# Outer chunk schedule with one more iteration unrolled ahead of the loop, and the per-engine semaphore wait helpers

A Trainium2 kernel in raw Bass, reviewed for correctness before it was run.

## The reference

~~~python
import numpy as np
import jax
import jax.numpy as jnp
def _softmax(x, axis=-1):
    return jax.nn.softmax(x, axis=axis)
def _gelu(x):
    return jax.nn.gelu(x, approximate=True)
def _silu(x):
    return jax.nn.silu(x)
def _sigmoid(x):
    return jax.nn.sigmoid(x)
def _layernorm(x, axis=-1, eps=1e-05):
    m = jnp.mean(x, axis=axis, keepdims=True)
    v = jnp.var(x, axis=axis, keepdims=True)
    return (x - m) / jnp.sqrt(v + eps)
def _scatter_add(tgt, idx, src, axis=0):
    return tgt.at[idx].add(src)
def _segment_sum(src, seg, n):
    return jax.ops.segment_sum(src, seg, n)
kernel_name = 'mk_recurrent_d2_jaxref_r8_3df33e'
def setup_inputs(seed: int=0):
    np.random.seed(seed)
    _w = jnp.asarray
    def _L0_attn_setup():
        import jax, jax.numpy as jnp
        import numpy as np
        N_HEAD = 16
        key = jax.random.key(seed)
        k1, k2, k3, k4, k5 = jax.random.split(key, 5)
        B, T, C = (8, 256, 128)
        hs = C // N_HEAD
        return {'ids': jax.random.normal(k1, (B, T, C), dtype=jnp.float32), 'qkv_w': jax.random.normal(k2, (3 * hs, C), dtype=jnp.float32) * C ** (-0.5), 'qkv_b': jax.random.normal(k3, (3 * hs,), dtype=jnp.float32) * 0.02, 'proj_w': jax.random.normal(k4, (C, C), dtype=jnp.float32) * C ** (-0.5), 'proj_b': jax.random.normal(k5, (C,), dtype=jnp.float32) * 0.02}
    _L0_attn_in = _L0_attn_setup()
    def _L0_ffn_setup():
        import jax, jax.numpy as jnp
        import numpy as np
        D_MODEL = 128
        HIDDEN = 128
        NUM_EXPERTS = 8
        TOP_K = 2
        key = jax.random.key(seed)
        ks = jax.random.split(key, 10)
        s = 0.02
        return {'x': jax.random.normal(ks[0], (2, 256, D_MODEL), dtype=jnp.float32), 'gate_w': jax.random.normal(ks[1], (NUM_EXPERTS, D_MODEL), dtype=jnp.float32) * s, 'up_w': jax.random.normal(ks[2], (NUM_EXPERTS, D_MODEL, HIDDEN), dtype=jnp.float32) * s, 'up_b': jnp.zeros((NUM_EXPERTS, HIDDEN), dtype=jnp.float32), 'down_w': jax.random.normal(ks[3], (NUM_EXPERTS, HIDDEN, D_MODEL), dtype=jnp.float32) * s, 'down_b': jnp.zeros((NUM_EXPERTS, D_MODEL), dtype=jnp.float32), 'sh_up_w': jax.random.normal(ks[4], (D_MODEL, HIDDEN), dtype=jnp.float32) * s, 'sh_up_b': jnp.zeros((HIDDEN,), dtype=jnp.float32), 'sh_down_w': jax.random.normal(ks[5], (HIDDEN, D_MODEL), dtype=jnp.float32) * s, 'sh_down_b': jnp.zeros((D_MODEL,), dtype=jnp.float32)}
    _L0_ffn_in = _L0_ffn_setup()
    def _L1_attn_setup():
        import jax, jax.numpy as jnp
        import numpy as np
        N_HEAD = 16
        key = jax.random.key(seed)
        ks = jax.random.split(key, 10)
        C = 128
        B, T = (4, 1024)
        s = 1.0 / np.sqrt(C)
        return {'x': jax.random.normal(ks[0], (B, T, C), dtype=jnp.float32), 'Wq': jax.random.normal(ks[1], (C, C), dtype=jnp.float32) * s, 'bq': jax.random.normal(ks[2], (C,), dtype=jnp.float32) * s, 'Wk': jax.random.normal(ks[3], (C, C), dtype=jnp.float32) * s, 'bk': jax.random.normal(ks[4], (C,), dtype=jnp.float32) * s, 'Wv': jax.random.normal(ks[5], (C, C), dtype=jnp.float32) * s, 'bv': jax.random.normal(ks[6], (C,), dtype=jnp.float32) * s, 'Wp': jax.random.normal(ks[7], (C, C), dtype=jnp.float32) * s, 'bp': jax.random.normal(ks[8], (C,), dtype=jnp.float32) * s}
    _L1_attn_in = _L1_attn_setup()
    def _L1_ffn_setup():
        import jax, jax.numpy as jnp
        import numpy as np
        B, S, H, E = (8, 512, 128, 8)
        TEMPERATURE = 1.0
        key = jax.random.key(seed)
        ks = jax.random.split(key, 7)
        s_h = 1.0 / np.sqrt(H).astype(np.float32)
        s_h2 = 1.0 / np.sqrt(H // 2).astype(np.float32)
        return {'hidden_states': jax.random.normal(ks[0], (B, S, H), jnp.float32), 'W1': jax.random.normal(ks[1], (H, H // 2), jnp.float32) * s_h, 'b1': jnp.zeros((H // 2,), jnp.float32), 'W2': jax.random.normal(ks[2], (H // 2, E), jnp.float32) * s_h2, 'b2': jnp.zeros((E,), jnp.float32), 'expert_W': jax.random.normal(ks[3], (E, H, H), jnp.float32) * s_h, 'expert_b': jax.random.normal(ks[4], (E, H), jnp.float32)}
    _L1_ffn_in = _L1_ffn_setup()
    _d = {'L0_attn_ids': _L0_attn_in['ids'], 'L0_attn_qkv_w': _L0_attn_in['qkv_w'], 'L0_attn_qkv_b': _L0_attn_in['qkv_b'], 'L0_attn_proj_w': _L0_attn_in['proj_w'], 'L0_attn_proj_b': _L0_attn_in['proj_b'], 'L0_ffn_gate_w': _L0_ffn_in['gate_w'], 'L0_ffn_up_w': _L0_ffn_in['up_w'], 'L0_ffn_up_b': _L0_ffn_in['up_b'], 'L0_ffn_down_w': _L0_ffn_in['down_w'], 'L0_ffn_down_b': _L0_ffn_in['down_b'], 'L0_ffn_sh_up_w': _L0_ffn_in['sh_up_w'], 'L0_ffn_sh_up_b': _L0_ffn_in['sh_up_b'], 'L0_ffn_sh_down_w': _L0_ffn_in['sh_down_w'], 'L0_ffn_sh_down_b': _L0_ffn_in['sh_down_b'], 'L1_attn_Wq': _L1_attn_in['Wq'], 'L1_attn_bq': _L1_attn_in['bq'], 'L1_attn_Wk': _L1_attn_in['Wk'], 'L1_attn_bk': _L1_attn_in['bk'], 'L1_attn_Wv': _L1_attn_in['Wv'], 'L1_attn_bv': _L1_attn_in['bv'], 'L1_attn_Wp': _L1_attn_in['Wp'], 'L1_attn_bp': _L1_attn_in['bp'], 'L1_ffn_W1': _L1_ffn_in['W1'], 'L1_ffn_b1': _L1_ffn_in['b1'], 'L1_ffn_W2': _L1_ffn_in['W2'], 'L1_ffn_b2': _L1_ffn_in['b2'], 'L1_ffn_expert_W': _L1_ffn_in['expert_W'], 'L1_ffn_expert_b': _L1_ffn_in['expert_b']}
    _x0 = _d['L0_attn_ids']
    _d['L0_attn_ids'] = jax.random.normal(jax.random.fold_in(jax.random.key(seed), 1), (8, 512, 128), dtype=_x0.dtype)
    del _x0
    return _d
def reference(L0_attn_ids, L0_attn_qkv_w, L0_attn_qkv_b, L0_attn_proj_w, L0_attn_proj_b, L0_ffn_gate_w, L0_ffn_up_w, L0_ffn_up_b, L0_ffn_down_w, L0_ffn_down_b, L0_ffn_sh_up_w, L0_ffn_sh_up_b, L0_ffn_sh_down_w, L0_ffn_sh_down_b, L1_attn_Wq, L1_attn_bq, L1_attn_Wk, L1_attn_bk, L1_attn_Wv, L1_attn_bv, L1_attn_Wp, L1_attn_bp, L1_ffn_W1, L1_ffn_b1, L1_ffn_W2, L1_ffn_b2, L1_ffn_expert_W, L1_ffn_expert_b):
    def _L0_attn_ref(ids, qkv_w, qkv_b, proj_w, proj_b):
        import jax, jax.numpy as jnp
        import numpy as np
        N_HEAD = 16
        B, T, C = ids.shape
        hs = qkv_w.shape[0] // 3
        qkv = ids @ qkv_w.T + qkv_b
        q, k, v = jnp.split(qkv, 3, axis=-1)
        wei = jnp.einsum('btd,bsd->bts', q, k)
        tril = jnp.tril(jnp.ones((T, T), dtype=bool))
        wei = jnp.where(tril, wei, jnp.float32(0.0))
        out_h = jnp.einsum('bts,bsd->btd', wei, v)
        out = jnp.tile(out_h, (1, 1, N_HEAD))
        return out @ proj_w.T + proj_b
    def _L0_ffn_ref(x, gate_w, up_w, up_b, down_w, down_b, sh_up_w, sh_up_b, sh_down_w, sh_down_b):
        import jax, jax.numpy as jnp
        import numpy as np
        D_MODEL = 128
        HIDDEN = 128
        NUM_EXPERTS = 8
        TOP_K = 2
        b, s, d = x.shape
        xf = x.reshape(-1, d)
        shared = jax.nn.silu(x @ sh_up_w + sh_up_b) @ sh_down_w + sh_down_b
        logits = xf @ gate_w.T
        scores = jax.nn.softmax(logits, axis=-1)
        topk_w, topk_i = jax.lax.top_k(scores, TOP_K)
        topk_w = topk_w / (topk_w.sum(axis=-1, keepdims=True) + 1e-20)
        comb = (jax.nn.one_hot(topk_i, NUM_EXPERTS, dtype=xf.dtype) * topk_w[..., None]).sum(axis=1)
        h = jnp.einsum('nd,edh->neh', xf, up_w) + up_b
        h = jax.nn.silu(h)
        ye = jnp.einsum('neh,ehd->ned', h, down_w) + down_b
        y = jnp.einsum('ned,ne->nd', ye, comb).reshape(b, s, d)
        return y + shared
    def _L1_attn_ref(x, Wq, bq, Wk, bk, Wv, bv, Wp, bp):
        import jax, jax.numpy as jnp
        import numpy as np
        N_HEAD = 16
        B, T, C = x.shape
        H = N_HEAD
        d = C // H
        def proj_heads(W, b):
            h = x @ W.T + b
            return h.reshape(B, T, H, d).transpose(0, 2, 1, 3)
        q = proj_heads(Wq, bq)
        k = proj_heads(Wk, bk)
        v = proj_heads(Wv, bv)
        q = jax.nn.softmax(q, axis=-1)
        k = jax.nn.softmax(k, axis=-1)
        k_sum = k.sum(axis=-2, keepdims=True)
        D_inv = 1.0 / (q * k_sum).sum(axis=-1, keepdims=True)
        context = jnp.einsum('bhnd,bhnv->bhdv', k, v)
        out = jnp.einsum('bhqd,bhdv->bhqv', q, context)
        out = out * D_inv + q
        out = out.transpose(0, 2, 1, 3).reshape(B, T, C)
        return out @ Wp.T + bp
    def _L1_ffn_ref(hidden_states, W1, b1, W2, b2, expert_W, expert_b):
        import jax, jax.numpy as jnp
        import numpy as np
        B, S, H, E = (8, 512, 128, 8)
        TEMPERATURE = 1.0
        h = jax.nn.relu(jnp.einsum('bsh,hf->bsf', hidden_states, W1) + b1)
        logits = jnp.einsum('bsf,fe->bse', h, W2) + b2
        probs = jax.nn.softmax(logits / TEMPERATURE, axis=-1)
        sel = jnp.argmax(probs, axis=-1)
        out = jnp.zeros_like(hidden_states)
        for e in range(E):
            mask = (sel == e)[..., None].astype(hidden_states.dtype)
            xe = hidden_states * mask
            ye = jnp.einsum('bsh,hd->bsd', xe, expert_W[e]) + expert_b[e]
            out = out + ye * mask
        return out
    x = L0_attn_ids
    xn = _layernorm(x, axis=-1)
    s = _L0_attn_ref(xn, L0_attn_qkv_w, L0_attn_qkv_b, L0_attn_proj_w, L0_attn_proj_b)
    g = _silu(_L0_ffn_ref(xn, L0_ffn_gate_w, L0_ffn_up_w, L0_ffn_up_b, L0_ffn_down_w, L0_ffn_down_b, L0_ffn_sh_up_w, L0_ffn_sh_up_b, L0_ffn_sh_down_w, L0_ffn_sh_down_b))
    x = x + s * g
    xn = _layernorm(x, axis=-1)
    s = _L1_attn_ref(xn, L1_attn_Wq, L1_attn_bq, L1_attn_Wk, L1_attn_bk, L1_attn_Wv, L1_attn_bv, L1_attn_Wp, L1_attn_bp)
    g = _silu(_L1_ffn_ref(xn, L1_ffn_W1, L1_ffn_b1, L1_ffn_W2, L1_ffn_b2, L1_ffn_expert_W, L1_ffn_expert_b))
    x = x + s * g
    return x
_drawn_inputs = setup_inputs
def setup_inputs(seed=0):
    import zlib
    import numpy as np
    out = dict(_drawn_inputs(seed))
    spreads = {'L0_ffn_up_b': (0.0, 0.1),
     'L0_ffn_down_b': (0.0, 0.1),
     'L0_ffn_sh_up_b': (0.0, 0.1),
     'L0_ffn_sh_down_b': (0.0, 0.1),
     'L1_ffn_b1': (0.0, 0.8),
     'L1_ffn_b2': (0.0, 0.728)}
    factors = {'L0_attn_proj_b': 200.0,
     'L1_attn_Wq': 3.107,
     'L1_attn_bq': 30.649,
     'L1_attn_Wk': 5.339,
     'L1_attn_bk': 64.0,
     'L1_attn_bv': 4.993,
     'L1_attn_bp': 4.728}
    for name, (base, spread) in spreads.items():
        noise = np.random.default_rng([zlib.crc32(name.encode()), seed]).standard_normal(out[name].shape)
        drawn = base * np.exp(spread * noise) if base else spread * noise
        out[name] = jnp.asarray(drawn.astype(out[name].dtype))
    for name, factor in factors.items():
        out[name] = (out[name] * factor).astype(out[name].dtype)
    return out
~~~

## The kernel before

This version passed the check below.

Parts that the change does not touch are left out, as marked.

~~~python
from contextlib import ExitStack
import numpy as np
import concourse.bass as bass
from concourse import mybir
ALU = mybir.AluOpType
ACT = mybir.ActivationFunctionType
AX_X = mybir.AxisListType.X
F32 = mybir.dt.float32
FR = mybir.dt.float32r
U32 = mybir.dt.uint32
P = 128
C = 128
B, T = 8, 512
NT = T // P
E = 8
EX = E + 1
HS = 8
NH = C // HS
F1 = C // 2
EPS = 1e-5
TINY = 1e-20
Q_ROW, K_ROW, V_ROW, G_ROW = 0, 32, 64, 96
PR = G_ROW + E
KVG = PR - K_ROW
K_COL, V_COL, G_COL = 0, V_ROW - K_ROW, G_ROW - K_ROW
C_ID, C_TRI, C_BLK, C_IND, C_FOLD, C_IOTA, C_M2, C_M24, C_ONE = 0, 128, 256, 384, 400, 408, 416, 417, 418
C_SEL = 546
NCONST = C_SEL + E * C
V_UP, V_PR, V_PROJ, V_SHD, V_B1 = 0, EX, EX + 1, EX + 2, EX + 3
NVEC = EX + 4
R_QKV, R_EXP, R_PROJ = 0, 3 * C, 3 * C + E * C
NROW = R_PROJ + NT * C
def build_program(nc, x, consts, w_pr, w_up, w_dn, w_pj, b_dn, vecs, rows, w_qkv, w_ex, w_p1, w_r1, w_r2, out):
    with ExitStack() as ctx:
        def sb(name, shape, dt=F32):
            return ctx.enter_context(nc.sbuf_tensor(name, shape, dt))
        def sem(name):
            return ctx.enter_context(nc.semaphore(name))
# ... lines 39 to 62 left out
        prj, kT = sb("prj", [PR, T]), sb("kT", [HS, T])
        kvg = sb("kvg", [P, NT, KVG])
        wm = sb("wm", [P, T])
        st_sum = sb("st_sum", [HS, (NT - 1) * HS])
        ohT = sb("ohT", [HS, T])
        sTb = sb("sTb", [P, T])
        top8, topi = sb("top8", [P, NT, E]), sb("topi", [P, NT, E], U32)
        topf = sb("topf", [P, NT, 2])
        lsh, esh = sb("lsh", [P, NT, E]), sb("esh", [P, NT, E])
        onehot = sb("onehot", [P, NT, 2, E])
        tot, e12, den, rden = sb("tot", [P, NT]), sb("e12", [P, NT]), sb("den", [P, NT]), sb("rden", [P, NT])
        w12 = sb("w12", [P, NT, 2])
        ohw = sb("ohw", [P, NT, 2, E])
        comb = sb("comb", [P, NT, E])
        comb3 = sb("comb3", [P, NT, 3 * E], FR)
        combT = sb("combT", [3 * E, T], FR)
        act_s = [sb(f"act_s{i}", [P, T]) for i in range(2)]
        act_c = [sb(f"act_c{i}", [P, T]) for i in range(2)]
        act_h = [sb(f"act_h{i}", [P, T], FR) for i in range(4)]
        act_l = [sb(f"act_l{i}", [P, T], FR) for i in range(4)]
        g0T, pT = sb("g0T", [P, T]), sb("pT", [P, T])
        st1, mv1, ve1, rs1 = sb("st1", [P, NT, 6]), sb("mv1", [P, NT, 2]), sb("ve1", [P, NT]), sb("rs1", [P, NT])
        xn1 = sb("xn1", [P, NT, C])
        xh1, xl1 = sb("xh1", [P, T], FR), sb("xl1", [P, T], FR)
        qk_max = sb("qk_max", [P, NT, 2 * NH])
        qk = sb("qk", [P, NT, 2 * C])
        vv = sb("vv", [P, NT, C + 1])
        qk_sum, qk_rs = sb("qk_sum", [P, NT * 2 * NH]), sb("qk_rs", [P, NT * 2 * NH])
        ctxn = sb("ctxn", [P, C + NH])
        qT = sb("qT", [P, T])
        dinv = sb("dinv", [P, NT, NH])
        att = sb("att", [P, NT, C])
        attT = sb("attT", [P, T])
        hT = sb("hT", [F1 + 1, T])
        top8b, topib = sb("top8b", [P, NT, E]), sb("topib", [P, NT, E], U32)
        topfb = sb("topfb", [P, NT])
        mask = sb("mask", [P, NT, E])
        prod = [sb(f"prod{i}", [P, 2, NT, C]) for i in range(2)]
        sum4 = [sb(f"sum4{i}", [P, NT, C]) for i in range(2)]
        sum2 = [sb(f"sum2{i}", [P, 2, C]) for i in range(2)]
        sel1 = sb("sel1", [P, NT, C])
        g1, sg = sb("g1", [P, NT, C]), sb("sg", [P, NT, C])
        ps = [ctx.enter_context(nc.psum_tensor(f"bank{i}", [P, 512], F32)) for i in range(8)]
        UP = ps[0:2]
        CB, Y = ps[2], ps[3]
        Z0, Z1, Z2, Z3 = ps[4:8]
        ident = cst[:, C_ID:C_ID + P]
        tri = cst[:, C_TRI:C_TRI + P]
        ones2 = cst[0:2, C_ONE:C_ONE + P]
        S = {}
        for name in (
            "dve_passed pool_passed early_in late_in x0_in x_in out_done "
            "w_split fold_done consts_ready memset_ready "
            "bn0 stats0 ve0 rstd0 xn0 xT0 xh0 xl0 prj0 prj_sb kvg_ps kvg_sb wei wm stp st_sb oh_ps oh_sb sT_ps sT_sb "
            "top8 topi topf lsh esh onehot tot e12 den rden w12 ohw comb combh comb3 combT_ps combT "
            "up silu cbc scaled act_h act_l down g0 pT pTT x1 "
            "bn1 stats1 ve1 rstd1 xn1 xT1 xh1 xl1 qkv v_sb qk_max qk_sub qk_exp qk_sum qk_rs qk_sm ctx ctx_sb "
            "qT_ps qT nd dinv att_m att attT_ps attT s1 hT_ps hT lg top8b topib topfb mask ex prod sum4 sum2 sel1 g1 sg fin"
        ).split():
            S[name] = sem(name)
        block = ctx.enter_context(nc.Block())
        def upto_next(c):
            return min(c + 2, B) if isinstance(c, int) else c + 2
        def schedule(eng, first, iteration):
            first()
            iteration(0, True, False, True)
            with eng.Fori(1, B - 1) as i:
                iteration(i, True, True, True)
            iteration(B - 1, True, True, False)
            iteration(B, False, True, False)
        @block.sync
        def _(sp):
            def x_dram(a, c, n=1):
                return a[c:c + n].rearrange("b (t p) d -> p (b t) d", p=P)
            sp.dma_start(xs[:, 0], x_dram(x, 0)).then_inc(S["x0_in"], 16)
            for dst, src in ((cst, consts), (vec, vecs), (wpr, w_pr), (row, rows), (bdn, b_dn), (wpj, w_pj), (wup, w_up)):
                sp.dma_start(dst[:, :], src).then_inc(S["early_in"], 16)
            sp.dma_start(xs[:, 1:B].rearrange("p b t d -> p (b t) d"), x_dram(x, 1, B - 1)).then_inc(S["x_in"], 16)
            sp.dma_start(wdn[:, :], w_dn).then_inc(S["early_in"], 16)
            for dst, src in ((wqkv, w_qkv), (wex, w_ex), (wp1, w_p1), (wr1, w_r1), (wr2, w_r2)):
                sp.dma_start(dst[:, :], src).then_inc(S["late_in"], 16)
            def store(c):
                sp.wait_ge(S["fin"], c + 1)
                sp.dma_start(out[bass.ds(c, 1)].rearrange("b (t p) d -> p (b t) d", p=P),
                             xs[:, bass.ds(c, 1)].rearrange("p b t d -> p (b t) d")).then_inc(S["out_done"], 16)
            with sp.Fori(0, B) as c:
                store(c)
            sp.wait_ge(S["out_done"], 16 * B)
        @block.tensor
        def _(pe):
            def wait(name, n):
                pe.wait_ge(S[name], n)
            def mm(o, l, r, start=True, stop=True):
                return nc.tensor.matmul(o, l, r, start=start, stop=stop, skip_group_check=True)
            def mm3(o, lh, ll, rh, rl, start=True, stop=True):
                mm(o, lh, rh, start, False)
                mm(o, lh, rl, False, False)
                return mm(o, ll, rh, False, stop)
            def transpose_tiles(o, src, w, n):
                for t in range(NT):
                    last = nc.tensor.transpose(o(t), src(t), ident[0:n, 0:n])
                return last
            def a_xT(c):
                wait("xn0", c + 1)
                wait("combT", c)
                transpose_tiles(lambda t: Z0[:, t * P:(t + 1) * P], lambda t: xn0[:, t, :], P, P).then_inc(S["xT0"], 1)
            def a_prj(c):
                wait("xl0", c + 1)
                wait("sT_sb", c)
                mm3(Z1[0:PR, :], wpr_h[:, :], wpr_l[:, :], xh0[:, :], xl0[:, :]).then_inc(S["prj0"], 1)
            def a_kvg(c):
                wait("prj_sb", c + 1)
                wait("oh_sb", c)
                transpose_tiles(lambda t: Z2[:, t * PR:(t + 1) * PR], lambda t: prj[:, t * P:(t + 1) * P],
                                PR, PR).then_inc(S["kvg_ps"], 1)
            def a_wei(c):
                wait("xl0", c + 1)
                for t in range(NT):
                    s = slice(t * P, (t + 1) * P)
                    last = mm(Z0[:, s], kT[:, s], prj[Q_ROW:Q_ROW + HS, s])
                last.then_inc(S["wei"], 1)
            def a_state(c):
                wait("kvg_sb", c + 1)
                for t in range(NT - 1):
                    n = NT - 1 - t
                    v = kvg[:, t, V_COL:V_COL + HS].rearrange("p (o d) -> p o d", o=1).broadcast_to([P, n, HS])
                    last = mm(Z1[0:HS, t * HS:(NT - 1) * HS].rearrange("p (j d) -> p j d", d=HS),
                              kvg[:, t, K_COL:K_COL + HS], v, start=(t == 0), stop=(t == NT - 2))
                last.then_inc(S["stp"], 1)
            def a_out(c):
                wait("wm", c + 1)
                wait("st_sb", c + 1)
                for t in range(NT):
                    s = slice(t * P, (t + 1) * P)
                    last = mm(Z2[0:HS, s], kvg[:, t, V_COL:V_COL + HS], wm[:, s], stop=(t == 0))
                    if t:
                        last = mm(Z2[0:HS, s], st_sum[:, (t - 1) * HS:t * HS], prj[Q_ROW:Q_ROW + HS, s], start=False)
                last.then_inc(S["oh_ps"], 1)
            def a_sT(c):
                wait("oh_sb", c + 1)
                mm(Z1[:, :], wsum[:, :], ohT[:, :]).then_inc(S["sT_ps"], 1)
            def a_comb(c):
                wait("comb3", c + 1)
                wait("wm", c + 1)
                transpose_tiles(lambda t: Z0[0:3 * E, t * P:(t + 1) * P], lambda t: comb3[:, t, :].bitcast(F32),
                                3 * E, P).then_inc(S["combT_ps"], 1)
            def which(k):
                return E if k == 0 else k - 1
            def m_up(c, k):
                wait("silu", c * EX + k - 1) if k >= 2 else wait("silu", c * EX)
                if k == 0:
                    wait("prod", c * 2 * NT - 2 * NT) if not isinstance(c, int) or c >= 1 else None
                e = which(k)
                mm3(UP[k % 2][:, :], wup_h[:, e * C:(e + 1) * C], wup_l[:, e * C:(e + 1) * C],
                    xh0[:, :], xl0[:, :]).then_inc(S["up"], 1)
            def m_bcast(c, k):
                wait("scaled", c * E + k - 1)
                if k == 1:
                    wait("sg", c - 1) if not isinstance(c, int) or c >= 2 else None
                    wait("combT", c + 1)
                mm(CB[:, :], sel_s[:, (k - 1) * C:k * C], combT[0:2 * E, :]).then_inc(S["cbc"], 1)
# ... lines 224 to 242 left out
            QB = [Z2, Z3]
            def b_qkv(c, t):
# ... lines 245 to 254 left out
                mm(o, xl1[:, s], wqkv_h[:, :], False, False)
                mm(o, xh1[:, s], wqkv_l[:, :], False, True).then_inc(S["qkv"], 1)
            def b_hid(c):
                wait("xl1", c + 1)
# ... lines 259 to 287 left out
            def e_expert(c, n):
                t, half = n // 2, n % 2
                if n == 0:
                    wait("silu", (c + 2) * EX) if c_has_next else wait("silu", B * EX)
                else:
                    if n >= 2:
                        wait("prod", c * 2 * NT + n - 1)
                s = slice(t * P, (t + 1) * P)
                h = slice(half * 4 * C, (half + 1) * 4 * C)
                o = UP[n % 2][:, :]
                mm(o, ones_s[:, :], row_s[:, R_EXP + half * 4 * C:R_EXP + (half + 1) * 4 * C], stop=False)
                mm(o, xh1[:, s], wex_h[:, h], False, False)
                mm(o, xl1[:, s], wex_h[:, h], False, False)
                mm(o, xh1[:, s], wex_l[:, h], False, True).then_inc(S["ex"], 1)
            def e_proj(c):
                wait("attT", c + 1)
                if c_has_next:
                    wait("scaled", (c + 2) * E)
                mm(CB[:, :], ones_s[:, :], row_s[:, R_PROJ:R_PROJ + T], stop=False)
                for t in range(NT):
                    s = slice(t * P, (t + 1) * P)
                    last = mm(CB[:, s], attT[:, s], wp1[:, :], start=False, stop=(t == NT - 1))
                last.then_inc(S["s1"], 1)
            def first():
                wait("consts_ready", 1)
                mm(Z1[0:HS, 0:C], cst[:, C_FOLD:C_FOLD + HS], wpj[:, :]).then_inc(S["fold_done"], 1)
                wait("sT_sb", 0)
                stage_a(0)
            def stage_a(c):
                for f in (a_xT, a_prj, a_kvg, a_wei, a_state, a_out, a_sT, a_comb):
                    f(c)
            def iteration(i, has_m, has_l1, has_next):
                nonlocal c_has_next
                c_has_next = has_m
                j = i - 1
                LAG = 3
                beside = {0: [b_xT], 1: [], 2: [lambda c: b_qkv(c, 0)], 3: [lambda c: b_qkv(c, 1), b_hid],
                          4: [lambda c: b_qkv(c, 2)], 5: [lambda c: b_qkv(c, 3), b_logits], 8: [b_ctx, b_qT],
                          10: [b_nd], 11: [b_attT]}
                for k in range(EX + LAG):
                    if has_m:
                        if k < EX:
                            m_up(i, k)
                        if 1 <= k < EX:
                            m_bcast(i, k)
                        if k >= LAG:
                            m_down(i, k - LAG)
                    if has_l1:
                        for f in beside.get(k, []):
                            f(j)
                after = {1: [a_xT], 2: [a_prj], 3: [a_kvg, a_wei], 4: [a_state], 5: [a_out], 6: [a_sT], 7: [a_comb]}
                for n in range(2 * NT):
                    if has_l1:
                        e_expert(j, n)
                        if n == 4:
                            e_proj(j)
                    if has_m and n == 3:
                        m_pT(i)
                    if has_next:
                        for f in after.get(n, []):
                            f(i + 1)
            c_has_next = True
            schedule(pe, first, iteration)
        @block.scalar
        def _(act):
            def wait(name, n):
                act.wait_ge(S[name], n)
            def identity(o, i, **kw):
                return nc.scalar.activation(o, i, ACT.Identity, **kw)
            def a_xh(c):
                wait("xT0", c + 1)
                wait("up", c * EX)
                identity(xh0[:, :], Z0[:, :]).then_inc(S["xh0"], 1)
            def a_prj(c):
                wait("prj0", c + 1)
                wait("oh_ps", c)
                identity(prj[:, :], Z1[0:PR, :], bias=vec[0:PR, V_PR:V_PR + 1])
                identity(kT[:, :], Z1[K_ROW:K_ROW + HS, :], bias=vec[K_ROW:K_ROW + HS, V_PR:V_PR + 1]).then_inc(S["prj_sb"], 1)
            def a_state(c):
                wait("stp", c + 1)
                identity(st_sum[:, :], Z1[0:HS, 0:(NT - 1) * HS]).then_inc(S["st_sb"], 1)
            def a_exp(c):
                wait("lsh", c + 1)
                wait("w12", c)
                nc.scalar.activation(esh[:, :, :], lsh[:, :, :], ACT.Exp).then_inc(S["esh"], 1)
            def a_oh(c):
                wait("oh_ps", c + 1)
                wait("sT_ps", c)
                identity(ohT[:, :], Z2[0:HS, :]).then_inc(S["oh_sb"], 1)
            def a_sTb(c):
                wait("sT_ps", c + 1)
                wait("pT", c)
                identity(sTb[:, :], Z1[:, :], bias=vec[:, V_PROJ:V_PROJ + 1]).then_inc(S["sT_sb"], 1)
            def a_combT(c):
                wait("combT_ps", c + 1)
                wait("down", c * EX)
                identity(combT[:, :], Z0[0:3 * E, :]).then_inc(S["combT"], 1)
            def m_silu(c, k):
                e = E if k == 0 else k - 1
                wait("up", c * EX + k + 1)
                dst = act_s[k % 2]
                if k == 0:
                    wait("scaled", c * E)
                elif k >= 3:
                    wait("scaled", c * E + k - 2)
                elif k == 2:
                    wait("act_l", c * EX + 1)
                    wait("act_h", c * EX + 1)
                nc.scalar.activation(dst[:, :], UP[k % 2][:, :], ACT.Silu, bias=vec[:, V_UP + e:V_UP + e + 1]).then_inc(S["silu"], 1)
            def m_high(c, k):
                if k == 0:
                    wait("silu", c * EX + 1)
                    src = act_s[0]
                else:
                    wait("scaled", c * E + k)
                    src = act_c[k % 2]
                wait("down", c * EX + k - 3) if k >= 4 else wait("down", c * EX)
                identity(act_h[k % 4][:, :], src[:, :]).then_inc(S["act_h"], 1)
            def m_gate(c):
                wait("down", c * EX + EX)
                wait("pT", c)
                nc.scalar.activation(g0T[:, :], Y[:, :], ACT.Silu, bias=vec[:, V_SHD:V_SHD + 1]).then_inc(S["g0"], 1)
            def b_xh(c):
                wait("xT1", c + 1)
                wait("ex", c * 2 * NT)
                identity(xh1[:, :], Z0[:, :]).then_inc(S["xh1"], 1)
            def b_v(c, t):
                wait("qkv", c * NT + t + 1)
                if t == 0:
                    wait("ctx", c)
                identity(vv[:, t, 0:C], [Z2, Z3][t % 2][:, 2 * C:3 * C]).then_inc(S["v_sb"], 1)
            def b_exp(c, t):
                wait("qk_sub", c * NT + t + 1)
                nc.scalar.activation(qk[:, t, :], qk[:, t, :], ACT.Exp).then_inc(S["qk_exp"], 1)
            def b_relu(c):
                wait("hT_ps", c + 1)
                wait("lg", c)
                nc.scalar.activation(hT[0:F1, :], Z0[0:F1, :], ACT.Relu, bias=vec[0:F1, V_B1:V_B1 + 1]).then_inc(S["hT"], 1)
            def b_qT(c):
                wait("qT_ps", c + 1)
                wait("nd", c)
                identity(qT[:, :], Z1[:, :]).then_inc(S["qT"], 1)
            def b_attT(c):
                wait("attT_ps", c + 1)
                wait("s1", c)
                identity(attT[:, :], Z1[:, :]).then_inc(S["attT"], 1)
            def e_gate(c):
                wait("sel1", c * NT + NT)
                wait("sg", c)
                nc.scalar.activation(g1[:, :, :], sel1[:, :, :], ACT.Silu).then_inc(S["g1"], 1)
            def first():
                act.wait_ge(S["early_in"], 16 * 8)
                identity(sel_s[:, :], cst[0:2 * E, C_SEL:C_SEL + E * C])
                identity(ones_s[:, :], ones2).then_inc(S["consts_ready"], 1)
                wait("fold_done", 1)
                identity(wsum[:, :], Z1[0:HS, 0:C]).then_inc(S["consts_ready"], 1)
                for f in (a_xh, a_prj, a_state, a_exp, a_oh, a_sTb, a_combT):
                    f(0)
            def iteration(i, has_m, has_l1, has_next):
                j = i - 1
                beside = {0: [b_xh], 2: [lambda c: b_v(c, 0)], 3: [lambda c: b_v(c, 1), b_relu], 4: [lambda c: b_v(c, 2)],
                          5: [lambda c: b_v(c, 3)] + [lambda c, t=t: b_exp(c, t) for t in range(NT)],
                          9: [b_qT], 11: [b_attT]}
                for k in range(EX + 3):
                    if has_m:
                        if k < EX:
                            m_silu(i, k)
                        if 1 <= k <= EX:
                            m_high(i, k - 1)
                    if has_l1:
                        for f in beside.get(k, []):
                            f(j)
                if has_m:
                    m_gate(i)
                if has_next:
                    for f in (a_xh, a_prj, a_state, a_exp, a_oh, a_sTb, a_combT):
                        f(i + 1)
                if has_l1:
                    e_gate(j)
            schedule(act, first, iteration)
        @block.vector
        def _(dve):
            v = nc.vector
            def wait(name, n):
                dve.wait_ge(S[name], n)
            def passed():
                dve.sem_inc(S["dve_passed"], 1)
            def stats(c, tag, st, mv, src):
                passed()
                for t in range(NT):
                    last = v.bn_stats(st[:, t, :], src(t))
                last.then_inc(S["bn" + tag], 1)
                wait("bn" + tag, c + 1)
                passed()
                for t in range(NT):
                    last = v.bn_aggr(mv[:, t, :], st[:, t, :])
                last.then_inc(S["stats" + tag], 1)
            def normalise(c, tag, xn, src, mv, rs):
                wait("rstd" + tag, c + 1)
                wait("xT" + tag, c)
                for t in range(NT):
                    last = v.tensor_scalar(xn[:, t, :], src(t), mv[:, t, 0:1], rs[:, t:t + 1], ALU.subtract, ALU.mult)
                last.then_inc(S["xn" + tag], 1)
            def x_of(c):
                if isinstance(c, int):
                    return lambda t: xs[:, c, t, :]
                return lambda t: xs[:, bass.ds(c, 1), t, :].rearrange("p o d -> p (o d)")
            def a_stats(c):
                wait("rstd0", c)
                stats(c, "0", st0, mv0, x_of(c))
            def a_norm(c):
                normalise(c, "0", xn0, x_of(c), mv0, rs0)
            def a_xl(c):
                wait("xh0", c + 1)
                wait("up", c * EX)
                v.tensor_tensor(xl0[:, :], Z0[:, :], xh0[:, :].bitcast(F32), ALU.subtract).then_inc(S["xl0"], 1)
            def a_kvg(c):
                wait("kvg_ps", c + 1)
                wait("oh_ps", c)
                v.tensor_copy(kvg[:, :, :], Z2[:, 0:NT * PR].rearrange("p (t n) -> p t n", t=NT)[:, :, K_ROW:PR]).then_inc(S["kvg_sb"], 1)
            def a_wm(c):
                wait("wei", c + 1)
                v.tensor_tensor(wm[:, :].rearrange("p (t n) -> p t n", t=NT), Z0[:, :].rearrange("p (t n) -> p t n", t=NT),
                                tri.rearrange("p (o n) -> p o n", o=1).broadcast_to([P, NT, P]), ALU.mult).then_inc(S["wm"], 1)
            def a_top(c):
                wait("kvg_sb", c + 1)
                wait("lsh", c)
                passed()
                for t in range(NT):
                    last = v.max(top8[:, t, :], kvg[:, t, G_COL:G_COL + E])
                last.then_inc(S["top8"], 1)
                wait("top8", c + 1)
                passed()
                for t in range(NT):
                    last = v.max_index(topi[:, t, :], top8[:, t, :], kvg[:, t, G_COL:G_COL + E])
                last.then_inc(S["topi"], 1)
                wait("topi", c + 1)
                v.tensor_copy(topf[:, :, :], topi[:, :, 0:2]).then_inc(S["topf"], 1)
                wait("topf", c + 1)
                wait("ohw", c)
                v.tensor_tensor(onehot[:, :, :, :].rearrange("p t k e -> p (t k) e"),
                                cst[:, C_IOTA:C_IOTA + E].rearrange("p (o e) -> p o e", o=1).broadcast_to([P, NT * 2, E]),
                                topf[:, :, :].rearrange("p t (k o) -> p (t k) o", o=1).broadcast_to([P, NT * 2, E]),
                                ALU.is_equal).then_inc(S["onehot"], 1)
            def a_den(c):
                wait("esh", c + 1)
                v.tensor_reduce(tot[:, :], esh[:, :, :], AX_X, ALU.add).then_inc(S["tot"], 1)
                wait("e12", c + 1)
                wait("tot", c + 1)
                v.scalar_tensor_tensor(den[:, :], tot[:, :], TINY, e12[:, :], ALU.mult, ALU.add).then_inc(S["den"], 1)
                wait("den", c + 1)
# ... lines 539 to 551 left out
            def m_x1(c):
                wait("pTT", c + 1)
                x_c = xs[:, c] if isinstance(c, int) else xs[:, bass.ds(c, 1)].rearrange("p o t d -> p (o t) d")
                v.tensor_tensor(x_c, Y[:, :].rearrange("p (t d) -> p t d", t=NT), x_c, ALU.add).then_inc(S["x1"], 1)
            def l_stats(c):
# ... lines 557 to 636 left out
                wait("fin", c)
                v.tensor_tensor(sg[:, :, :], CB[:, :].rearrange("p (t d) -> p t d", t=NT), g1[:, :, :], ALU.mult).then_inc(S["sg"], 1)
            def split(h, l, w):
                v.tensor_copy(h[:, :], w[:, :]).then_inc(S["w_split"], 1)
                nsplit[0] += 1
                wait("w_split", nsplit[0])
                v.tensor_tensor(l[:, :], w[:, :], h[:, :].bitcast(F32), ALU.subtract).then_inc(S["w_split"], 1)
                nsplit[0] += 1
            def stack(s, r, w, m):
                v.tensor_scalar(r[:, :], w[:, :], m, None, ALU.mult).then_inc(S["w_split"], 1)
                nsplit[0] += 1
                wait("w_split", nsplit[0])
                v.tensor_tensor(s[:, :], w[:, :], r[:, :].bitcast(F32), ALU.subtract).then_inc(S["w_split"], 1)
                nsplit[0] += 1
            nsplit = [0]
            def first():
                wait("x0_in", 16)
                a_stats(0)
                wait("early_in", 16 * 8)
                split(wpr_h, wpr_l, wpr)
                a_norm(0)
                split(wup_h, wup_l, wup)
                stack(bdn_s, bdn_r, bdn, cst[0:3 * E, C_M24:C_M24 + 1])
                a_xl(0)
                a_kvg(0)
                a_wm(0)
                a_top(0)
                a_den(0)
                split(wdn_h, wdn_l, wdn)
                stack(row_s, row_r, row, cst[0:2, C_M2:C_M2 + 1])
                wait("late_in", 16 * 5)
                split(wqkv_h, wqkv_l, wqkv)
                split(wex_h, wex_l, wex)
                split(wr1_h, wr1_l, wr1)
                v.memset(vv[:, :, C:C + 1], 1.0)
                v.memset(hT[F1:F1 + 1, :], 1.0).then_inc(S["memset_ready"], 1)
                wait("x_in", 16)
            def iteration(i, has_m, has_l1, has_next):
                j = i - 1
                beside = {0: [l_norm, b_xl], 2: [lambda c: b_max(c, 0)], 3: [lambda c: b_max(c, 1)], 4: [lambda c: b_max(c, 2)],
                          5: [lambda c: b_max(c, 3), b_top], 7: [b_soft], 9: [b_ctx], 10: [b_att]}
                for k in range(EX + 3):
                    if has_m and 1 <= k < EX:
                        m_scale(i, k)
                    if has_l1:
                        for f in beside.get(k, []):
                            f(j)
                after = {0: [a_stats], 1: [a_norm, a_xl], 4: [a_kvg, a_wm, a_top], 6: [a_den]}
                for n in range(2 * NT):
                    if has_l1:
                        e_prod(j, n)
                    if has_m and n == 2:
                        m_pT(i)
                    if has_m and n == 4:
                        m_x1(i)
                        l_stats(i)
                    if has_next:
                        for f in after.get(n, []):
                            f(i + 1)
                if has_l1:
                    e_sg(j)
            schedule(dve, first, iteration)
        @block.gpsimd
        def _(pool):
            g = nc.gpsimd
            def wait(name, n):
                pool.wait_ge(S[name], n)
            def passed():
                pool.sem_inc(S["pool_passed"], 1)
            def rstd(c, tag, mv, ve, rs):
                wait("stats" + tag, c + 1)
                passed()
                g.tensor_scalar(ve[:, :], mv[:, :, 1], EPS, 1.0, ALU.add, ALU.mult).then_inc(S["ve" + tag], 1)
                wait("ve" + tag, c + 1)
                wait("xn" + tag, c)
                g.tensor_tensor(rs[:, :], ve[:, :], mhalf[:, :], ALU.pow).then_inc(S["rstd" + tag], 1)
            def a_rstd(c):
                rstd(c, "0", mv0, ve0, rs0)
            def l_rstd(c):
                rstd(c, "1", mv1, ve1, rs1)
            def a_lsh(c):
                wait("top8", c + 1)
                wait("esh", c)
                g.tensor_tensor(lsh[:, :, :], top8[:, :, :], top8[:, :, 0:1].broadcast_to([P, NT, E]), ALU.subtract).then_inc(S["lsh"], 1)
            def a_comb(c):
                wait("esh", c + 1)
                wait("den", c)
                g.tensor_tensor(e12[:, :], esh[:, :, 0], esh[:, :, 1], ALU.add).then_inc(S["e12"], 1)
                wait("rden", c + 1)
                g.tensor_tensor(w12[:, :, :], esh[:, :, 0:2], rden[:, :].rearrange("p (t o) -> p t o", o=1).broadcast_to([P, NT, 2]),
                                ALU.mult).then_inc(S["w12"], 1)
                wait("w12", c + 1)
                wait("onehot", c + 1)
                g.tensor_tensor(ohw[:, :, :, :].rearrange("p t k e -> p (t k) e"), onehot[:, :, :, :].rearrange("p t k e -> p (t k) e"),
                                w12[:, :, :].rearrange("p t (k o) -> p (t k) o", o=1).broadcast_to([P, NT * 2, E]),
                                ALU.mult).then_inc(S["ohw"], 1)
                wait("ohw", c + 1)
                g.tensor_tensor(comb[:, :, :], ohw[:, :, 0, :], ohw[:, :, 1, :], ALU.add).then_inc(S["comb"], 1)
                wait("comb", c + 1)
                wait("combT_ps", c)
                passed()
                g.tensor_copy(comb3[:, :, 0:E], comb[:, :, :])
                g.tensor_copy(comb3[:, :, 2 * E:3 * E], comb[:, :, :]).then_inc(S["combh"], 1)
                wait("combh", c + 1)
                g.tensor_tensor(comb3[:, :, E:2 * E], comb[:, :, :], comb3[:, :, 0:E].bitcast(F32), ALU.subtract).then_inc(S["comb3"], 1)
            def m_low(c, k):
                wait("act_h", c * EX + k + 1)
                wait("down", c * EX + k - 3) if k >= 4 else wait("down", c * EX)
                src = act_s[0] if k == 0 else act_c[k % 2]
                g.tensor_tensor(act_l[k % 4][:, :], src[:, :], act_h[k % 4][:, :].bitcast(F32), ALU.subtract).then_inc(S["act_l"], 1)
            def e_sum(c, t):
                wait("prod", c * 2 * NT + 2 * t + 2)
                b = t % 2
                wait("sum2", c * NT + t - 1) if t >= 1 else None
                g.tensor_tensor(sum4[b][:, :, :], prod[b][:, 0], prod[b][:, 1], ALU.add).then_inc(S["sum4"], 1)
                wait("sum4", c * NT + t + 1)
                wait("sel1", c * NT + t - 1) if t >= 1 else None
                g.tensor_tensor(sum2[b][:, :, :], sum4[b][:, 0:2, :], sum4[b][:, 2:4, :], ALU.add).then_inc(S["sum2"], 1)
                wait("sum2", c * NT + t + 1)
                if t == 0:
                    wait("g1", c)
                g.tensor_tensor(sel1[:, t, :], sum2[b][:, 0, :], sum2[b][:, 1, :], ALU.add).then_inc(S["sel1"], 1)
            def e_fin(c):
                wait("sg", c + 1)
                x_c = xs[:, c] if isinstance(c, int) else xs[:, bass.ds(c, 1)].rearrange("p o t d -> p (o t) d")
                g.tensor_tensor(x_c, x_c, sg[:, :, :], ALU.add).then_inc(S["fin"], 1)
            def first():
                g.memset(mhalf[:, :], -0.5).then_inc(S["memset_ready"], 1)
                wait("memset_ready", 1)
                a_rstd(0)
                a_lsh(0)
                a_comb(0)
            def iteration(i, has_m, has_l1, has_next):
                j = i - 1
                if has_m:
# ... lines 772 to 786 left out
                if has_l1:
                    e_sum(j, 3)
                    e_fin(j)
            schedule(pool, first, iteration)
def constants():
    c = np.zeros((P, NCONST), np.float32)
# ... lines 793 to 806 left out
def kernel(**inputs):
    import concourse.bacc as bacc
    from concourse.bass_utils import run_bass_kernel_spmd
    a = {k: np.asarray(v) for k, v in inputs.items()}
# ... lines 811 to 840 left out
    aps = {k: nc.dram_tensor(k, v.shape, mybir.dt.from_np(v.dtype), kind="ExternalInput").ap() for k, v in arrays.items()}
    out = nc.dram_tensor("out", (B, T, C), F32, kind="ExternalOutput").ap()
# ... lines 843 to 846 left out
~~~

## The change

The kernel runs a software pipeline over eight batch chunks on four compute engines, with layer 0 of chunk i beside layer 1 of chunk i-1 and the front of chunk i+1. The change writes iteration 1 out with Python integers and starts the hardware loop at 2, so the pipeline's early trips have wait thresholds known at build time. The `wait` helpers of the four engines then emit nothing when the threshold is a known integer of zero or less, because every semaphore already satisfies it. The aim is fewer sequencer instructions during fill, with the arithmetic and ordering unchanged.

~~~diff
--- before.py
+++ after.py
@@ -125,9 +125,10 @@
             return min(c + 2, B) if isinstance(c, int) else c + 2
         def schedule(eng, first, iteration):
             first()
             iteration(0, True, False, True)
-            with eng.Fori(1, B - 1) as i:
+            iteration(1, True, True, True)
+            with eng.Fori(2, B - 1) as i:
                 iteration(i, True, True, True)
             iteration(B - 1, True, True, False)
             iteration(B, False, True, False)
         @block.sync
@@ -150,9 +151,10 @@
             sp.wait_ge(S["out_done"], 16 * B)
         @block.tensor
         def _(pe):
             def wait(name, n):
-                pe.wait_ge(S[name], n)
+                if not isinstance(n, int) or n > 0:
+                    pe.wait_ge(S[name], n)
             def mm(o, l, r, start=True, stop=True):
                 return nc.tensor.matmul(o, l, r, start=start, stop=stop, skip_group_check=True)
             def mm3(o, lh, ll, rh, rl, start=True, stop=True):
                 mm(o, lh, rh, start, False)
@@ -350,9 +352,10 @@
             schedule(pe, first, iteration)
         @block.scalar
         def _(act):
             def wait(name, n):
-                act.wait_ge(S[name], n)
+                if not isinstance(n, int) or n > 0:
+                    act.wait_ge(S[name], n)
             def identity(o, i, **kw):
                 return nc.scalar.activation(o, i, ACT.Identity, **kw)
             def a_xh(c):
                 wait("xT0", c + 1)
@@ -468,9 +471,10 @@
         @block.vector
         def _(dve):
             v = nc.vector
             def wait(name, n):
-                dve.wait_ge(S[name], n)
+                if not isinstance(n, int) or n > 0:
+                    dve.wait_ge(S[name], n)
             def passed():
                 dve.sem_inc(S["dve_passed"], 1)
             def stats(c, tag, st, mv, src):
                 passed()
@@ -699,9 +703,10 @@
         @block.gpsimd
         def _(pool):
             g = nc.gpsimd
             def wait(name, n):
-                pool.wait_ge(S[name], n)
+                if not isinstance(n, int) or n > 0:
+                    pool.wait_ge(S[name], n)
             def passed():
                 pool.sem_inc(S["pool_passed"], 1)
             def rstd(c, tag, mv, ve, rs):
                 wait("stats" + tag, c + 1)
~~~

## The check

The check is the build for the chip, then a run in the instruction-level simulator with its race detector on. The run must end, and the outputs must be finite and agree with the reference within bounds. The ways it can end:

A. it passes
B. a data race: two accesses to the same memory (SBUF, PSUM or DRAM) that nothing orders, a PSUM bank conflict among them
C. a semaphore race: a wait that different increments can meet, or an increment or clear that is not ordered with a wait and can change what the wait sees
D. deadlock or hang: instructions wait on each other for ever, whether the build finds the cycle, the simulator stops, or the run times out
E. NaN or inf turns up in an output or on the way
F. wrong values: finite, but they differ from the reference by more than the check allows
G. a read of memory that was never written or still holds another tile's data, or an access out of bounds
H. the build refuses the kernel: no space, an operand or instruction that the hardware rules do not allow, or a check of the builder such as low-precision accumulation
I. the chip stops the program with an error

## The review, before the run

**Trip coverage.** Before, `schedule` ran 0, the loop over 1..6, then 7 and 8. Now it runs 0, 1, the loop over 2..6, then 7 and 8. Each i still runs once and in order. PE, ACT, DVE and Pool all go through `schedule`, so no engine can be one trip out of step. SP keeps its own `Fori(0, B)` and waits on `fin` at c+1, which still reaches 8. Totals are unchanged: `silu` 72, `prod` 64, `scaled` 64, `fin` 8.

**Dropped waits.** The helper drops a wait only if `n` is a Python int and `n <= 0`. Semaphores start at zero and the visible code only increments them, so such a wait blocked nothing and ordered nothing. Register expressions in the loop are not ints and keep their wait. The direct `act.wait_ge(S["early_in"], 16 * 8)` is untouched.

**Setup hazard on Z1.** `first()` on PE writes `Z1[0:HS, 0:C]`, ACT reads it into `wsum`, and `a_prj(0)` overwrites Z1. `wait("sT_sb", 0)` never protected this. The real chain is `xl0 >= 1` on PE, from DVE's `a_xl(0)`, which waits for `xh0 >= 1`, from an ACT instruction queued after the `wsum` copy. It survives.

**`memset_ready`.** Pool and DVE both increment it, and Pool waits for 1. DVE's increment follows `a_den(0)`, which waits for Pool's `e12`, issued after Pool's wait. Only Pool's own memset can satisfy it, as before.

**Integer branches at i=1, j=0.**
- `m_up(1, 0)` waits `silu >= 9`. Its `prod` threshold is 8 - 8 = 0 and is dropped. No expert matmul has used UP yet, so nothing is lost.
- `m_bcast(1, 1)` skips `sg`, since c < 2. The loop form would have waited for 0. It keeps `scaled >= 8` and `combT >= 2`. CB has had no `e_proj` yet.
- `upto_next(0)` gives min(2, 8) = 2, equal to the register form c + 2.
- `e_expert(0, 0)` has `c_has_next` true and waits `silu >= 18`, which ACT reaches in iteration 1.
- `e_proj(0)` waits `scaled >= 16`, which DVE reaches in the same iteration.
- - `x_of`, `m_x1` and `e_fin` each have an integer form, already used in iterations 0, 7 or 8.

**First loop trip, i=2.** `prod` threshold is 8, `sg` is 1 and `silu` is 18. All are produced by the peeled trip, so UP and CB reuse stays guarded across the new boundary.

**Deadlock.** The program order of real waits on every engine is unchanged, and no threshold rises. No new cycle can form.

**Races from losing a loop boundary.** The 0-to-1 boundary is now straight-line. Cross-engine order there comes from semaphores, for example `wait("silu", c * EX)` before UP is rewritten and `wait("down", c * EX)` before `act_h` is rewritten. Iterations 7 to 8 already ran straight-line under the same helpers.

**Waits beside compute.** Removing a zero wait can leave one real wait directly before an instruction, as in `normalise(0)` and `a_kvg(0)`. The real wait remains. The `passed()` increments before `bn_stats`, `max` and the Pool copies are untouched.

**Shapes, banks, numerics, capacity.** No tensor, PSUM bank, operand, `start` flag or dtype changes. No semaphore is added. One more unrolled body enlarges each engine's program and allocates no data memory.

**Least trusted place.** The omitted bodies (`m_down`, `b_*`, `l_*`, `e_prod`, Pool's iteration) now run with integer j=0 while `has_m`, `has_l1` and `has_next` are all true. That combination is new as integers. Each part has run with integers in iterations 0, 7 or 8, and the visible integer tests are written for general c, so a special case that breaks here is unlikely.

Chances: A 93%, B 2%, C 1%, D 1.5%, E 0.3%, F 0.7%, G 0.5%, H 0.8%, I 0.2%.

Forecast: A.

## The result

The version passed the check.

## Which parts matter

Each of these was run through the same check:

- the change without its part at lines 154 to 154 (from `pe.wait_ge(S[name], n)`) of the kernel before: passed the check
- the change without its part at lines 354 to 354 (from `act.wait_ge(S[name], n)`) of the kernel before: passed the check
- the change without its part at lines 472 to 472 (from `dve.wait_ge(S[name], n)`) of the kernel before: passed the check

## Why

**Dropped waits.** The helper skips `wait_ge` only under `if not isinstance(n, int) or n > 0:` being false, so only for a known integer of zero or less. Such a wait is met whatever the other engines have done, so it ordered nothing. Thresholds built from a loop register are not Python integers and stay.

Three runs each put back one engine's unconditional wait, on PE, ACT or DVE, and all passed. None of these guards is needed alone for the pass, which fits waits that have no effect. The full change passing is what shows that dropping them does no harm under the check.

**Trips.** `schedule` now runs 0 and 1, five loop trips for 2 to 6, then 7 and 8, which is nine iterations as before. All four compute engines use it. Leaving `Fori(1, B - 1)` beside the new call would have run iteration 1 twice and put the counts raised in the iterations one trip ahead of their thresholds (not run).

**UP banks across the boundary from 1 to 2.** `m_up(2, 0)` waits for `silu` at 18 and, by `wait("prod", c * 2 * NT - 2 * NT)`, for `prod` at 16 - 8 = 8. Iterations 0 and 1 give nine `silu` increments each. The `prod` waits in `e_sum` imply eight increments per chunk, so 8 means that both UP banks have been read for chunk 0. `m_up(2, 1)` has no `prod` wait, but it follows in PE order. At i=1 the threshold is 0 and the wait is dropped, which is harmless since no `e_expert` has yet run.

**CB.** `m_bcast(1, 1)` skips the `sg` wait because c is an integer below 2; the loop form would have waited for 0. `e_proj(0)` writes CB only after `scaled` reaches 16, and `m_bcast(2, 1)` waits for `sg` at 1, which `e_sg(0)` raises after reading CB.

**Z1 at setup.** The dropped `wait("sT_sb", 0)` stands just before `stage_a(0)`, yet never guarded the `wsum` copy. PE's `a_prj(0)` waits for `xl0` at 1; DVE's `a_xl(0)` waits for `xh0` at 1; ACT raises that by an activation behind the copy in its queue. The Trainium skill's PSUM page states that ScalarE's queue is strict FIFO and that an engine-attached increment fires on completion.

**`memset_ready`.** Two engines raise it and Pool waits for 1. DVE's increment follows `a_den(0)`, which waits for `e12`, which Pool raises after that very wait. Pool's own memset is the only one that can meet it.

**Slips that would matter.** A guard of `n > 1` would drop first-chunk waits such as `wait("xn0", c + 1)`, and PE could transpose `xn0` before DVE wrote it (not run). Testing only `isinstance(n, int)` without the sign would drop every wait that the helpers issue in the unrolled iterations (not run).

**Not settled.** Not run: putting back Pool's unconditional wait, all four together, or the old loop bounds with the guards kept. The left-out bodies with integer j=0 are covered only by the pass. Nothing shown gives a time.

## On a chip

The removed waits could never block, so the code gives no reason for a chip to order accesses differently, but the gaps between instructions during fill may change. A simulator pass does not exercise real timing; the Trainium skill's PSUM page states that two engines on one bank and quadrant at once raise an error, so the remaining semaphores must hold there too. Whether the change saves time on a chip rests on nothing shown.

## The review in hindsight

The forecast was right. The deciding step was "such a wait blocked nothing and ordered nothing", joined with the remark that register expressions in the loop keep their waits. Those two lines reduce the change to a trip count and the special cases at i=1.

The review then counted that trip with numbers: `prod` 0, `silu` 18 for `e_expert(0, 0)`, `scaled` 16 for `e_proj(0)`, and the boundary values at i=2. It did not take `wait("sT_sb", 0)` at its apparent purpose, but found the chain through `xl0` and `xh0` that really protects Z1.

Its least trusted place was well chosen. It could have narrowed it further: iteration 7 already ran with integers and with `has_m` and `has_l1` both true, so at i=1 the new flag pairing is `has_next` beside `has_l1`, and what else is new is the integers i=1, j=0 and i+1=2 that the bodies receive.

## What to carry to other kernels

When waits are removed, sort them by whether the threshold could ever have blocked; one of zero or less, on a semaphore that starts at zero and is only incremented, orders nothing, and here the pass held with the guard on all four engines and with the unconditional wait put back on PE, ACT or DVE alone. A zero wait that stands where protection seems needed should send the reader to find the wait that really orders the two accesses. When a trip is moved out of a loop, count the trips once for every engine, work each threshold at the new first loop trip, and check every branch that tests for a Python integer.
